# A change to a kernel

A Trainium2 kernel in raw Bass. Each change is traced through the code before it is run; then its result is given, and at the end why.

## The inputs

From the reference program:

~~~python
kernel_name = 'mk_macaron_d1_jaxref_r8_b83ca2'
~~~

The reference program's inputs, by name, type and shape:

~~~text
L0_attn_x: float32 [2, 1024, 256]
L0_attn_wq: float32 [256, 16, 128]
L0_attn_wk: float32 [256, 16, 128]
L0_attn_wv: float32 [256, 16, 128]
L0_attn_wo: float32 [16, 128, 256]
L0_ffn_gate_w: float32 [8, 256]
L0_ffn_w_up: float32 [704, 256]
L0_ffn_w_gate: float32 [704, 256]
L0_ffn_w_down: float32 [256, 704]
L0_ffn_up_A: float32 [8, 16, 256]
L0_ffn_up_B: float32 [8, 704, 16]
L0_ffn_gate_A: float32 [8, 16, 256]
L0_ffn_gate_B: float32 [8, 704, 16]
L0_ffn_down_A: float32 [8, 16, 704]
L0_ffn_down_B: float32 [8, 256, 16]
~~~

## The kernel

This version passes the check below. Parts that the changes do not touch are left out, as marked.

~~~python
from contextlib import ExitStack
import numpy as np
import concourse.bass as bass
from concourse import mybir
ALU = mybir.AluOpType
ACT = mybir.ActivationFunctionType
AX = mybir.AxisListType
F32 = mybir.dt.float32
F32R = mybir.dt.float32r
BF16 = mybir.dt.bfloat16
U32 = mybir.dt.uint32
I32 = mybir.dt.int32
ds = bass.ds
P = 128
BATCH, SEQ, D = 2, 1024, 256
TOKENS = BATCH * SEQ
TILES = TOKENS // P
SEQ_TILES = SEQ // P
KT = D // P
CHUNK = 512
CHUNKS = TOKENS // CHUNK
CT = CHUNK // P
HEADS, HD = 16, 128
PAIRS = HEADS // 2
EXPERTS, RANK, HIDDEN = 8, 16, 704
ER = EXPERTS * RANK
FULL = HIDDEN // P
TAIL = HIDDEN - FULL * P
HT = FULL + 1
# ... lines 30 to 48 left out
U, G, S0, S1, D1, D2, OUT0, OUT1 = range(8)
MASK_BANK, SPREAD_BANKS = S0, [S1, S0, S1, S0]
FIRST_MASK_BANK, FIRST_SPREAD_BANKS = D1, [D2, D1, D2, D1]
LN_BANKS = [(U, G), (S0, S1), (D1, D2), (OUT0, OUT1)]
LOGIT_BANKS = [U, G, D2, U]
TURNED_BANKS = [D1, D1, D1, OUT0]
T_BANK, PV_BANK = 4, 6
FIRST_PROJECTIONS = [U, S1, S0, D1]
MISC_BANKS = [1, 3, 7, 3, 7, 7, 7, 7]
UNITS = 4
STEPS = UNITS * SEQ_TILES
T_LAG, PV_LAG, OUT_LAG = 2, 5, 8
# ... lines 61 to 66 stand in the diff
DRAIN_SPLIT_AT, DRAIN_SPLITS = 3, EARLY_SPLITS
GROUPS_AT = [0, 1, 2, 3, 4, 6, 8, 10]
UNIT_GROUPS = 12
KINDS = ["v", "k", "q", "o"]
RAW_OF = {"k": 0, "q": 1, "v": 2, "o": 2}
def tile_groups(i):
    first = 1 - i % 2
    out = []
    while first <= i + 1 - i % 2:
        n = min(4, i + 2 - i % 2 - first)
        out.append((first, n))
        first += n
    return out
def build(nc, x_in, ffn_w, expand_w, attn_w, rope_w, out):
    with ExitStack() as ctx:
        def sem(name):
            return ctx.enter_context(nc.semaphore(name))
        def sbuf(stack, name, shape, dt=F32):
            return stack.enter_context(nc.sbuf_tensor(name, shape, dt))
# ... lines 86 to 88 left out
        ident = sbuf(ctx, "ident", [P, P])
# ... lines 90 to 96 left out
        ps = ctx.enter_context(nc.psum_tensor("ps", [P, 8, 512], F32))
# ... lines 98 to 132 left out
        with ExitStack() as st:
# ... lines 134 to 154 left out
            v_h = sbuf(st, "v_h", [P, BATCH, SEQ_TILES, 256], F32R)
            v_l = sbuf(st, "v_l", [P, BATCH, SEQ_TILES, 256], F32R)
            pT_h = [sbuf(st, f"pT_h{i}", [P, 6 + 2 * i, 256], F32R) for i in range(2)]
            pT_l = [sbuf(st, f"pT_l{i}", [P, 6 + 2 * i, 256], F32R) for i in range(2)]
            probs = [sbuf(st, f"probs{i}", [P, P * (SEQ_TILES - 3 + i)]) for i in range(4)]
            oB_h = sbuf(st, "oB_h", [P, 2, 256], F32R)
            oB_l = sbuf(st, "oB_l", [P, 2, 256], F32R)
            neg_max = sbuf(st, "neg_max", [P, 4])
            row_sum = sbuf(st, "row_sum", [P, 4])
            inv_sum = sbuf(st, "inv_sum", [P, 4])
# ... lines 165 to 170 stand in the diff
        expand_loaded = sem("expand_loaded")
        expand_ready = sem("expand_ready")
        w_high = sem("w_high")
# ... lines 174 to 178 left out
        xn_ready = sem("xn_ready")
        xn_turned = sem("xn_turned")
        xn_high = sem("xn_high")
        xnT_ready = sem("xnT_ready")
# ... lines 183 to 198 left out
        up_done = sem("up_done")
        gate_done = sem("gate_done")
        silu_done = sem("silu_done")
        gate_weighed = sem("gate_weighed")
# ... lines 203 to 216 left out
        x_updated = sem("x_updated")
# ... lines 218 to 237 left out
        pT_high = sem("pT_high")
        pT_ready = sem("pT_ready")
# ... lines 240 to 245 left out
        def need(eng, semaphore, count):
            if not isinstance(count, int) or count > 0:
                eng.wait_ge(semaphore, count)
        def low(eng, dst, src, high):
            return eng.tensor_tensor(dst, src, high.bitcast(F32), ALU.subtract)
        def logitsT(c):
            return (up_act, hid)[c // 2][0:EXPERTS, c % 2, :]
        def rope_low_part(eng, index, u, k):
            eng.wait_ge(proj_high, index + 1)
            h, l = ((k_h, k_l), (q_h, q_l))[k % 2]
            cols = slice(512 * (k // 2), 512 * (k // 2) + 512)
            low(eng, l[u % 2][:, cols], rot[:, k % 2], h[u % 2][:, cols]).then_inc(proj_ready, 1)
        def xn_of(c, f):
            if c % 2 == 0:
                return xn
# ... lines 261 to 267 stand in the diff
            return ds(CHUNK * c, CHUNK)
        def block_cols(n):
            return slice(0, BLOCK0) if n == 0 else slice(BLOCK0 + BLOCK * (n - 1), BLOCK0 + BLOCK * n)
# ... lines 271 to 273 left out
        def w_a(w, kt, gate):
            at = OFF_A + kt * 2 * ER + gate * ER
            return w[:, at:at + ER]
        def w_route(w, kt):
            at = OFF_ROUTE + kt * EXPERTS
            return w[:, at:at + P]
        def stage(g, m):
            return HT * g + m
        def unit_of(t):
            return t // SEQ_TILES, t % SEQ_TILES
        def tile_at(p, t):
            return (p, t) if t >= 0 else (p - 1, t + STEPS)
        def groups_before(p, t):
            u, i = unit_of(t)
            return UNITS * UNIT_GROUPS * p + UNIT_GROUPS * u + GROUPS_AT[i]
        def groups_through(p, t):
            return groups_before(p, t) + len(tile_groups(t % SEQ_TILES))
        def side_work(p, t, first, last):
            if t >= STEPS:
                return None
            u, i = unit_of(t)
            k = i // 2
            if i % 2 == 0:
                if u == UNITS - 1 and last:
                    return None
                return "proj", (u + 1) % UNITS, 4 * (UNITS * p + u + 1) + k, k
            if first and u == 0:
                return "v", 0, k, k
            if u % 2 == 1:
                if u == UNITS - 1 and last:
# ... lines 304 to 309 stand in the diff
            if t < ROPE_LAG:
                work = None if first else side_work(p - 1, t - ROPE_LAG + STEPS, False, False)
            else:
                work = side_work(p, t - ROPE_LAG, first, last)
            return work if work and work[0] == "proj" else None
        def tile_of_step(p, t, lag, first):
            q, s = tile_at(p, t - lag)
            return None if (first and t < lag) or t - lag >= STEPS else (q, s)
        def chunk_of_step(p, t, lag, first):
            tile = tile_of_step(p, t, lag, first)
# ... lines 320 to 337 left out
        def _(sp):
# ... lines 339 to 345 left out
            def load_pair(p):
                for kind, last, count in (("k", "k", p), ("q", "q", p), ("v", "o", p), ("o", "v", p + 1)):
                    sp.wait_ge(wa_ready[last], count)
# ... lines 349 to 360 left out
            sp.wait_ge(xn_turned, KT * (2 * CHUNKS - 1))
# ... lines 362 to 370 left out
            sp.wait_ge(scores_done, STEPS * PAIRS)
            load_expand()
            for c in range(CHUNKS - 1):
                sp.wait_ge(x_updated, 2 * (CHUNKS + c) + 2)
                sp.dma_start(out_view[c], chunk_tiles(c)).then_inc(stored, 16)
            for half in range(2):
                tiles = slice(CT // 2 * half, CT // 2 * half + CT // 2)
                sp.wait_ge(x_updated, 2 * (2 * CHUNKS - 1) + half + 1)
# ... lines 379 to 382 left out
        def _(pool):
            pool.memset(ident[:], 0.0).then_inc(consts_made, 1)
# ... lines 385 to 392 left out
            def layer_norm(n, k=0):
                pool.wait_ge(ln_var, n + 1)
                pool.tensor_tensor(rstd[:, k], var_eps[:, k], minus_half[:], ALU.pow).then_inc(ln_rstd, 1)
            def split_ffn(f, n):
                pool.wait_ge(w_high, SPLITS * f + n + 1)
                at = block_cols(n)
                low(pool, w_l[:, at], w_in[:, at], w_h[:, at]).then_inc(w_ready, 1)
# ... lines 400 to 406 left out
            def um_low_part(g, s):
                pool.wait_ge(um_high, 4 * g + s + 1)
                low(pool, um_l[:, g % 2, s], part_sum[:, s % 2], um_h[:, g % 2, s]).then_inc(um_low, 1)
            def hid_low_part(g, m, j):
                pool.wait_ge(hid_high, 2 * stage(g, m) + j + 1)
                low(pool, hid_l[:, j], hid[:, j], hid_h[:, j]).then_inc(hid_low, 1)
            def mixed_low_part(g, m):
                pool.wait_ge(mixed_high, stage(g, m) + 1)
                low(pool, mixed_l[:], mixed[:], mixed_h[:]).then_inc(mixed_low, 1)
# ... lines 416 to 455 left out
            def attention(p, first, last):
                for t in range(STEPS + (DRAIN_STEPS if last else 0)):
                    q, s = tile_at(p, t - 1)
                    if s < STEPS and not (first and t == 0):
                        n = P * (s % SEQ_TILES + 1)
                        pool.wait_ge(inv_done, STEPS * q + s + 1)
                        pool.nop(nofuse=True)
                        pool.tensor_scalar(probs[s % 4][:, 0:n], probs[s % 4][:, 0:n], inv_sum[:, s % 4:s % 4 + 1], 1.0,
                                           ALU.mult, ALU.mult).then_inc(probs_ready, 1)
                    side = side_work(p, t, first, last)
                    if side and side[0] == "proj":
                        rope_sin(side[2], side[3] // 2)
# ... lines 468 to 473 stand in the diff
                                layer_norm(2 * CHUNKS + c, c % 2)
                        if 0 <= t - STEPS - DRAIN_SPLIT_AT - 1 < DRAIN_SPLITS:
                            split_ffn(1, t - STEPS - DRAIN_SPLIT_AT - 1)
            ffn(0)
# ... lines 478 to 485 stand in the diff
            attention(PAIRS - 1, False, True)
            ffn(1)
        @block.scalar
        def _(act):
            def split_ffn(f, n):
                act.wait_ge(w_loaded[n], 16 * (f + 1))
                at = block_cols(n)
                act.activation(w_h[:, at], w_in[:, at], ACT.Copy).then_inc(w_high, 1)
# ... lines 494 to 501 stand in the diff
            def mask_high_part(g, bank):
                act.wait_ge(mask_turned, g + 1)
                act.activation(maskT_h[:], ps[:, bank, :], ACT.Copy).then_inc(mask_high, 1)
            def keep_spread(g, e, banks):
                act.wait_ge(spread_done, 4 * g + e + 1)
                act.activation(spread[:, g % 2, e], ps[:, banks[e], :], ACT.Copy).then_inc(spread_kept, 1)
# ... lines 508 to 520 left out
            def silu(g, m, j):
# ... lines 522 to 525 left out
                act.activation(up_act[0:rows, j], ps[0:rows, bank, :], ACT.Silu).then_inc(silu_done, 1)
# ... lines 527 to 541 left out
            def ffn_chunk(f, c):
                g = CHUNKS * f + c
                ahead = c < CHUNKS - 1
                for m in range(HT):
# ... lines 546 to 558 left out
                    else:
# ... lines 560 to 562 left out
                        if f == 0 and not ahead:
                            split_pair("q", 0)
                            act.wait_ge(mixed_used, stage(g, FULL))
# ... lines 566 to 619 left out
            def swap_halves(index, bank):
                act.wait_ge(proj_cos, index + 1)
                need(act, proj_sin, index)
                act.activation(swapped[0:64], ps[64:128, bank, :], ACT.Copy)
                act.activation(swapped[64:128], ps[0:64, bank, :], ACT.Copy).then_inc(proj_swapped, 1)
# ... lines 625 to 633 left out
            def attention(p, first, last):
                for t in range(STEPS + (DRAIN_STEPS if last else 0)):
                    tile = tile_of_step(p, t, T_LAG + 1, first)
                    if tile:
                        q, s = tile
                        i = s % SEQ_TILES
                        half = P * (i % 2)
                        for n, (slot, count) in enumerate(tile_groups(i)):
                            act.wait_ge(turned, groups_before(q, s) + n + 1)
                            bank = T_BANK + (GROUPS_AT[i] + n) % 2
# ... lines 644 to 649 stand in the diff
                    chunk = chunk_of_step(p, t, PV_LAG + 1, first)
                    if chunk:
                        u, c, index, _, _ = chunk
                        dst = oA_h[:, 256 * c:256 * c + 256] if u % 2 == 0 else oB_h[:, c % 2]
                        act.wait_ge(pv_done, index + 1)
                        act.activation(dst, ps[:, PV_BANK, 0:256], ACT.Copy).then_inc(o_high, 1)
                    side = side_work(p, t, first, last)
                    if side and side[0] == "v":
                        value_high(side[2], side[1], side[3], misc_bank(t))
                    if t < STEPS:
                        view, a, n = score_view(t % 2, t % SEQ_TILES)
                        act.wait_ge(max_done, STEPS * p + t + 1)
                        if not (first and t < 4):
                            act.wait_ge(turned, groups_through(*tile_at(p, t - 4)))
                        act.activation(probs[t % 4][:, 0:a * n].rearrange("p (a n) -> p a n", a=a), view, ACT.Exp,
                                       bias=neg_max[:, t % 4:t % 4 + 1], scale=-1.0,
# ... lines 666 to 674 stand in the diff
                            split_pair(kind, p + (kind != "o"))
                    if last:
                        for c in range(EARLY_NORMS):
                            if t == STEPS + TURN_AT[c] + 1:
                                layer_norm_high(2 * CHUNKS + c, c, LN_BANKS[c])
                        if 0 <= t - STEPS - DRAIN_SPLIT_AT < DRAIN_SPLITS:
                            if t == STEPS + DRAIN_SPLIT_AT:
                                act.wait_ge(scores_done, STEPS * PAIRS)
                            split_ffn(1, t - STEPS - DRAIN_SPLIT_AT)
            ffn(0)
            rope_high(1, 0, 1)
            swap_halves(2, FIRST_PROJECTIONS[2])
            act.wait_ge(out_done, 2 * CHUNKS)
            split_pair("v", 0)
            swap_halves(3, FIRST_PROJECTIONS[3])
# ... lines 690 to 695 left out
        def _(dve):
            def layer_norm_stats(n, c, k=0):
                for tt in range(CT):
                    tile_stats(c, tt, k, tt == CT - 1)
                aggregate(n, k)
            def tile_stats(c, tt, k, is_last):
                ins = dve.bn_stats(stats[:, k, tt, :], x_sb[:, ds(CT * c + tt, 1), :].rearrange("p a d -> p (a d)"))
                if is_last:
                    ins.then_inc(ln_stats, 1)
            def aggregate(n, k):
                dve.wait_ge(ln_stats, n + 1)
                dve.nop(nofuse=True)
                for tt in range(CT):
                    ins = dve.bn_aggr(mean_var[:, k, tt, :], stats[:, k, tt, :])
# ... lines 710 to 712 left out
            def layer_norm(n, c, k=0, dst=xn, ahead=0, tiles=range(CT)):
                if tiles[0] == 0:
                    dve.wait_ge(ln_rstd, n + 1)
                    need(dve, xn_turned, KT * (n - ahead))
                for tt in tiles:
                    ins = dve.tensor_scalar(dst[:, tt, :], x_sb[:, ds(CT * c + tt, 1), :].rearrange("p a d -> p (a d)"),
# ... lines 719 to 726 stand in the diff
            def router(f):
                steps = [ROUTE_CHAIN * f]
                def link(ins):
# ... lines 730 to 732 left out
                def of_batch(b):
                    return slice(b * SEQ_TILES, (b + 1) * SEQ_TILES)
                def logits(tile):
                    return ps[:, TURNED_BANKS[tile // CT], EXPERTS * tile:EXPERTS * tile + EXPERTS]
                def spread_over(v, b):
                    return v[:, None, 2 * b:2 * b + 2].to_broadcast([P, SEQ_TILES, 2])
                for n, tiles in enumerate((range(TILES - CT), range(TILES - CT, TILES))):
# ... lines 740 to 779 left out
            def update_x(g, c, banks=(0, 1)):
                for k in banks:
                    dve.wait_ge(out_done, 2 * g + (k + 1))
                    tiles = x_sb[:, ds(CT * c + 2 * k, 2), :].rearrange("p a d -> p (a d)")
                    dve.scalar_tensor_tensor(out=tiles, in0=ps[:, OUT0 + k, :], scalar=0.5, in1=tiles,
                                             op0=ALU.mult, op1=ALU.add).then_inc(x_updated, 1)
            def pad_mask(g, c):
                need(dve, mask_turned, g)
                dve.tensor_copy(cm_pad[:, :, 0:MASK_ROWS], cm[:, ds(CT * c, CT), :]).then_inc(cm_padded, 1)
            def mask_low_part(g, bank):
                dve.wait_ge(mask_high, g + 1)
                low(dve, maskT_l[:], ps[:, bank, :], maskT_h[:]).then_inc(mask_low, 1)
# ... lines 792 to 797 left out
            def weigh_gate(g, m, j):
# ... lines 799 to 802 left out
                if m < FULL:
                    if m > 0:
                        dve.wait_ge(hid_low, 2 * FULL * g + 2 * m - 1 + j)
                    dve.wait_ge(gate_done, 2 * FULL * g + 2 * m + j + 1)
                    dve.tensor_tensor(hid[:, j], ps[:, G, :], spread[:, g % 2, EX_C1 + j], ALU.mult)\
                        .then_inc(gate_weighed, 1)
                else:
                    dve.wait_ge(hid_low, 2 * FULL * g + 2 * m - 1 + j)
                    dve.wait_ge(up_done, 2 * x + j + 1)
                    dve.tensor_tensor(hid[0:TAIL, j], ps[TAIL:2 * TAIL, G, :], spread[TAIL:2 * TAIL, g % 2, EX_C1 + j],
                                      ALU.mult).then_inc(gate_weighed, 1)
            def hidden(g, m, j):
                rows = P if m < FULL else TAIL
                x = stage(g, m)
                dve.wait_ge(gate_weighed, 2 * x + j + 1)
                dve.wait_ge(silu_done, 2 * x + j + 1)
                dve.tensor_tensor(hid[0:rows, j], up_act[0:rows, j], hid[0:rows, j], ALU.mult).then_inc(hid_done, 1)
            def mix(g, m):
# ... lines 821 to 823 left out
                if m > 0:
                    dve.wait_ge(mixed_low, FULL * g + m)
# ... lines 826 to 828 left out
            def tail_hid_low(g, j):
                dve.wait_ge(hid_high, 2 * stage(g, FULL) + j + 1)
                low(dve, hid_h[TAIL:P, j], hid[0:TAIL, j], hid_h[0:TAIL, j]).then_inc(tail_low, 1)
            def tail_mixed_low(g):
                dve.wait_ge(mixed_high, stage(g, FULL) + 1)
                low(dve, mixed_h[TAIL:P], mixed[0:TAIL], mixed_h[0:TAIL]).then_inc(tail_low, 1)
            def dm_part(g, j):
                dve.wait_ge(hid_used, 2 * stage(g, FULL) + j + 1)
# ... lines 837 to 844 left out
            def dm_low_part(g):
                dve.wait_ge(dm_high, g + 1)
                low(dve, dm_l[:], part_sum[:, 0], dm_h[:]).then_inc(dm_low, 1)
# ... lines 848 to 852 left out
            def ffn_chunk(f, c):
# ... lines 854 to 856 left out
                for m in range(HT):
                    if ahead and m == 0:
                        pad_mask(g + 1, c + 1)
                    if norm and m == 2:
                        dve.wait_ge(x_updated, 2 * g)
# ... lines 862 to 885 left out
                    if m == FULL and f == 0 and not ahead:
                        split_pair("q", 0)
                        dve.wait_ge(rope_loaded, 16)
                        rope_cos(0, 0, FIRST_PROJECTIONS[0])
# ... lines 890 to 897 left out
                    if m == FULL:
                        tail_hid_low(g, 1)
                        tail_mixed_low(g)
                if not ahead:
                    if f == 0:
                        rope_sum(0, 0)
                        rope_cos(1, 1, FIRST_PROJECTIONS[1])
# ... lines 905 to 918 stand in the diff
                    dve.memset(cm_pad[:], 0.0)
                    for c in range(CHUNKS + 1):
                        if c < CHUNKS:
# ... lines 922 to 924 left out
                            layer_norm_stats(c, c, c % 2)
                        if c > 0:
                            layer_norm(c - 1, c - 1, (c - 1) % 2, xn_of(c - 1, 0), min(c - 1, 1))
                        if c > 1:
                            layer_norm_low(c - 2, c - 2, LN_BANKS[c - 2])
                else:
                    dve.wait_ge(y_added, 8 * PAIRS)
                    dve.nop(nofuse=True)
                    last = 2 * CHUNKS + EARLY_NORMS
                    layer_norm_stats(last, EARLY_NORMS, EARLY_NORMS % 2)
# ... lines 935 to 946 left out
            def rope_cos(index, k, bank):
                dve.wait_ge(proj_done, index + 1)
                need(dve, proj_ready, index - 1)
                dve.tensor_tensor(rot[:, k % 2], ps[:, bank, :], rope[:, 0, 512 * (k // 2):512 * (k // 2) + 512],
                                  ALU.mult).then_inc(proj_cos, 1)
            def rope_sum(index, k):
                dve.wait_ge(proj_cos, index + 1)
                dve.wait_ge(proj_sin, index + 1)
                dve.tensor_tensor(rot[:, k % 2], rot[:, k % 2], rot_sin[:], ALU.add).then_inc(proj_rot, 1)
# ... lines 956 to 959 left out
            def invert_sum(p, t, first):
                tile = tile_of_step(p, t, 1, first)
                if tile:
                    q, s = tile
                    dve.wait_ge(exp_done, STEPS * q + s + 1)
                    dve.reciprocal(inv_sum[:, s % 4:s % 4 + 1], row_sum[:, s % 4:s % 4 + 1]).then_inc(inv_done, 1)
            def norm_early(n, c, d):
                k = c % 2
                if d == STATS_AT[c]:
                    dve.wait_ge(y_added, 8 * PAIRS - (6, 4, 2)[c])
                    dve.nop(nofuse=True)
                for tt in range(CT):
                    if d == STATS_AT[c] + tt * STATS_STEP[c]:
                        tile_stats(c, tt, k, tt == CT - 1)
                if d == STATS_AT[c] + CT * STATS_STEP[c]:
                    aggregate(n, k)
                if d == NORM_AT[c]:
                    if c == 0:
                        dve.wait_ge(proj_ready, UNITS * 4 * PAIRS)
                        dve.wait_ge(scores_done, STEPS * PAIRS - SEQ_TILES)
                    elif c == 1:
                        dve.wait_ge(scores_done, STEPS * PAIRS)
# ... lines 982 to 987 stand in the diff
                    if y:
                        b, c, index, _ = y
                        tiles = x_sb[:, SEQ_TILES * b + 2 * c:SEQ_TILES * b + 2 * c + 2, :].rearrange("p a d -> p (a d)")
                        dve.wait_ge(y_done, index + 1)
                        need(dve, y_added, index - 3)
                        dve.tensor_tensor(tiles, ps[:, misc_bank(t - 1), :], tiles, ALU.add).then_inc(y_added, 1)
                    turn = rotation_to_end(p, t, first, last)
                    if turn:
# ... lines 996 to 1001 stand in the diff
                        dve.nop(nofuse=True)
                        dve.tensor_tensor_reduce(out=view, in0=view,
                                                 in1=causal[:, SEQ - a * n:].rearrange("p (a n) -> p a n", a=a),
                                                 scale=-SCALE, scalar=HUGE, op0=ALU.add, op1=ALU.min,
                                                 accum_out=neg_max[:, t % 4:t % 4 + 1]).then_inc(max_done, 1)
                    if first and t < 2:
# ... lines 1008 to 1026 stand in the diff
                    elif side:
                        value_low(side[2], side[1], side[3], misc_bank(t))
                    chunk = chunk_of_step(p, t, PV_LAG + 1, first)
                    if chunk:
                        u, c, index, _, _ = chunk
                        h, l = ((oA_h[:, 256 * c:256 * c + 256], oA_l[:, 256 * c:256 * c + 256]) if u % 2 == 0
                                else (oB_h[:, c % 2], oB_l[:, c % 2]))
                        dve.wait_ge(o_high, index + 1)
# ... lines 1035 to 1040 stand in the diff
                    if last:
# ... lines 1042 to 1053 stand in the diff
            attention(PAIRS - 1, False, True)
            ffn(1)
        @block.tensor
        def _(pe):
            def product(dst, w, x, start, stop, skip=False):
                pe.matmul(dst, w[0], x[0], start=start, stop=False, skip_group_check=skip)
                pe.matmul(dst, w[0], x[1], start=False, stop=False, skip_group_check=skip)
                return pe.matmul(dst, w[1], x[0], start=False, stop=stop, skip_group_check=skip)
            def xnT(kt, cols):
                return xnT_h[:, kt, cols], xnT_l[:, kt, cols]
            def layer_norm(n, src=xn, banks=(OUT0, OUT1)):
                pe.wait_ge(xn_ready, n + 1)
                for kt in range(KT):
                    if banks == (OUT0, OUT1):
                        need(pe, xnT_ready, KT * n - (KT - 1) + kt)
                    for tt in range(CT):
                        ins = pe.transpose(ps[:, banks[kt], P * tt:P * tt + P], src[:, tt, P * kt:P * kt + P], ident[:])
                    ins.then_inc(xn_turned, 1)
            def router_logits(f, c):
                pe.wait_ge(w_ready, SPLITS * f + 1)
                pe.wait_ge(xnT_ready, KT * (8 * f + c + 1))
                if c == 3:
                    pe.wait_ge(logitsT_kept, 4 * f + 1)
                for kt in range(KT):
                    product(ps[:, LOGIT_BANKS[c], :], (w_route(w_h, kt), w_route(w_l, kt)), xnT(kt, chunk_cols(c)), kt == 0, False)
                    ins = pe.matmul(ps[:, LOGIT_BANKS[c], :], w_route(w_l, kt), xnT_l[:, kt, chunk_cols(c)], start=False,
                                    stop=(kt == KT - 1))
                ins.then_inc(logitsT_done, 1)
            def turn_logits(f, chunks):
                for c in chunks:
                    pe.wait_ge(logitsT_kept, 4 * f + c + 1)
                    for tt in range(CT):
                        at = EXPERTS * (CT * c + tt)
                        ins = pe.transpose(ps[:, TURNED_BANKS[c], at:at + EXPERTS], logitsT(c)[:, P * tt:P * tt + P],
                                           ident[0:EXPERTS, 0:EXPERTS])
                ins.then_inc(logits_ready, 1)
            bank_user = {}
            def bank_free(bank):
                if bank in bank_user:
# ... lines 1093 to 1099 stand in the diff
                head, b, at = u % 2, u // 2, 512 * (k // 2)
                cols = slice(SEQ * b + at, SEQ * b + at + 512)
                bank_free(bank)
                bank_user[bank] = "proj", index
                for kt in range(KT):
                    w = (h[:, kt, HD * head:HD * head + HD], l[:, kt, HD * head:HD * head + HD])
                    ins = product(ps[:, bank, :], w, xnT(kt, cols), kt == 0, kt == KT - 1)
                ins.then_inc(proj_done, 1)
            def low_rank_products(g, c, gate):
                for kt in range(KT):
                    ins = product(ps[:, (S1, S0)[gate], :], (w_a(w_h, kt, gate), w_a(w_l, kt, gate)),
                                  xnT(kt, chunk_cols(c)), kt == 0, kt == KT - 1)
                ins.then_inc(low_rank, 1)
            def turn_mask(g, bank):
                pe.wait_ge(cm_padded, g + 1)
                for tt in range(CT):
                    ins = pe.transpose(ps[:, bank, P * tt:P * tt + P], cm_pad[:, tt, :], ident[:])
                ins.then_inc(mask_turned, 1)
            def spread_out(g, e, banks):
                if e < EX_C1:
                    pe.matmul(ps[:, banks[e], :], expand[:, e], maskT_h[:], start=True, stop=True).then_inc(spread_done, 1)
                else:
                    pe.wait_ge(spread_kept, 4 * g + e - 1)
                    pe.matmul(ps[:, banks[e], :], expand[:, e], maskT_h[:], start=True, stop=False)
                    pe.matmul(ps[:, banks[e], :], expand[:, e], maskT_l[:], start=False, stop=True).then_inc(spread_done, 1)
# ... lines 1125 to 1133 left out
            def down_a(g, m, j):
                if m < FULL:
                    pe.wait_ge(hid_low, 2 * FULL * g + 2 * m + j + 1)
                    ins = product(ps[:, D1 + j, :], (in_block(w_h, m, AT_DOWN_A), in_block(w_l, m, AT_DOWN_A)),
                                  (hid_h[:, j], hid_l[:, j]), m == 0, False)
                else:
                    pe.wait_ge(tail_low, 3 * g + j + 1)
                    pe.matmul(ps[:, D1 + j, :], in_block(w_h, m, TAIL_DOWN_A), hid_h[:, j], start=False, stop=False)
                    ins = pe.matmul(ps[:, D1 + j, :], in_block(w_l, m, TAIL_DOWN_A), hid_h[:, j], start=False, stop=True)
                ins.then_inc(hid_used, 1)
            def down(g, m):
                if m < FULL:
                    pe.wait_ge(mixed_low, FULL * g + m + 1)
                else:
                    pe.wait_ge(tail_low, 3 * g + 3)
                for tt in range(CT):
                    tok = slice(P * tt, P * tt + P)
                    dst = ps[:, OUT0 + tt // 2, D * (tt % 2):D * (tt % 2) + D]
# ... lines 1152 to 1169 left out
            def slot_a(f, c, m):
                g = CHUNKS * f + c
                if c < CHUNKS - 1:
                    if m == 1:
                        if f == 0 and c >= 2:
                            pe.wait_ge(xnT_ready, KT * (CHUNKS + c - 1))
# ... lines 1176 to 1181 left out
                if f == 0 and c > 0 and m == 4:
                    if c < CHUNKS - 1:
                        pe.wait_ge(um_raw, 4 * (g + 1) + 4)
                    else:
                        pe.wait_ge(xnT_ready, KT * (CHUNKS + c - 1))
# ... lines 1187 to 1200 left out
            def ffn_chunk(f, c):
                g = CHUNKS * f + c
                for m in range(HT):
                    x = stage(g, m)
                    if c > 0 or m > 0:
                        before = (g, m - 1) if m > 0 else (g - 1, FULL)
                    else:
                        before = None
                    if c == 0:
                        pe.wait_ge(w_ready, SPLITS * f + m + 2)
                    if m < FULL:
                        if before:
                            pe.wait_ge(silu_done, 2 * x if m > 0 else 2 * x - 2)
                            base(U, m, AT_UP, c)
                        lora(U, g, m, AT_LORA_UP, UM_UP).then_inc(up_done, 1)
                        if before:
                            if m == 0:
                                pe.wait_ge(silu_done, 2 * x)
                            pe.wait_ge(gate_weighed, 2 * x)
# ... lines 1220 to 1228 left out
                        pe.wait_ge(silu_done, 2 * x + 1)
# ... lines 1230 to 1232 left out
                        pe.wait_ge(gate_weighed, 2 * x + 1)
                        lora(G, g, m, AT_LORA_GATE, UM_GATE_STEP).then_inc(gate_done, 1)
                        slot_b(f, c, m)
                        if m == 1 and c > 0:
                            pe.wait_ge(x_updated, 2 * g)
                        if before:
                            down(*before)
                    else:
                        pe.wait_ge(gate_weighed, 2 * x)
# ... lines 1242 to 1249 left out
                        if last and f == 0:
                            pe.wait_ge(silu_done, 2 * x)
                            first_projection(0)
                        pe.wait_ge(silu_done, 2 * x + 1)
                        pe.wait_ge(gate_weighed, 2 * x + 1)
# ... lines 1255 to 1262 left out
            def ffn(f):
# ... lines 1264 to 1293 left out
                    ffn_chunk(f, c)
                last = first + CHUNKS - 1
                if f == 0:
# ... lines 1297 to 1304 stand in the diff
                    first_projection(3)
                down_b(last)
            def values(index, b, k, bank):
                bank_free(bank)
                for half in range(2):
                    tok = SEQ * b + P * (2 * k + half)
                    for kt in range(KT):
                        ins = product(ps[:, bank, 256 * half:256 * half + 256], xnT(kt, slice(tok, tok + P)),
                                      (wa_h["v"][:, kt, :], wa_l["v"][:, kt, :]), kt == 0, kt == KT - 1)
                ins.then_inc(v_done, 1)
                bank_user[bank] = "v", index
            def side(p, t, first, last):
                work = side_work(p, t, first, last)
                if not work:
                    return
                kind, what, index, k = work
                if kind == "proj":
                    if t >= STEPS - SEQ_TILES and k < 2:
                        pe.wait_ge(wa_ready["kq"[k % 2]], p + 2)
                    project(index, what, k, misc_bank(t))
                else:
                    if first and t < SEQ_TILES and k == 0:
                        pe.wait_ge(wa_ready["v"], 1)
                    if t >= STEPS - SEQ_TILES and k == 0:
                        pe.wait_ge(wa_ready["v"], p + 2)
                    values(index, what, k, misc_bank(t))
            def scores(p, t, first):
                u, i = unit_of(t)
                view, a, n = score_view(t % 2, i)
                if not (first and t < 2):
                    pe.wait_ge(exp_done, STEPS * p + t - 1)
                elif t == 1:
                    bank_free(FIRST_PROJECTIONS[2])
                if i in (4, 5):
                    bank_free(2 * (t % 2) + 1)
                if i % 4 == 0:
                    pe.wait_ge(proj_ready, 4 * (UNITS * p + u) + 2 + i // 2)
                for part_at in range(a):
                    dst = ps[:, 2 * (t % 2) + part_at, 0:n]
                    keys = slice(n * part_at, n * part_at + n)
                    rows = slice(P * i, P * i + P)
                    ins = product(dst, (q_h[u % 2][:, rows], q_l[u % 2][:, rows]),
                                  (k_h[u % 2][:, keys], k_l[u % 2][:, keys]), True, True)
                ins.then_inc(scores_done, 1)
            def turn(q, s):
                i = s % SEQ_TILES
                pe.wait_ge(probs_ready, STEPS * q + s + 1)
                if q == 0 and s == 0:
                    bank_free(FIRST_PROJECTIONS[3])
                for n, (slot, count) in enumerate(tile_groups(i)):
                    need(pe, pT_ready, groups_before(q, s) + n - 1)
                    bank = T_BANK + (GROUPS_AT[i] + n) % 2
                    for k in range(count):
                        kt = 2 * (i // 2) + 1 - (slot + k)
                        ins = pe.transpose(ps[:, bank, P * k:P * k + P], probs[s % 4][:, P * kt:P * kt + P], ident[:])
                    ins.then_inc(turned, 1)
# ... lines 1361 to 1366 stand in the diff
                    pe.wait_ge(v_ready, 4 * (2 * q + u // 2) + 4)
                head, b = u % 2, u // 2
                order = [1, 0] + list(range(2, 2 * c + 2))
                for slot in order:
                    kt = 2 * c + 1 - slot
                    w = tuple(v[:, b, kt, HD * head:HD * head + HD] for v in (v_h, v_l))
                    q = slice(P if slot == 0 else 0, 2 * P)
                    ins = product(ps[:, PV_BANK, q], w, (pT_h[c % 2][:, slot, q], pT_l[c % 2][:, slot, q]),
                                  slot == order[0], slot == order[-1], skip=True)
                ins.then_inc(pv_done, 1)
            def project_out(b, c, index, q, bank):
# ... lines 1378 to 1381 left out
                for half in range(2):
                    at = slice(256 * c + P * half, 256 * c + P * half + P)
                    for head in range(2):
                        o = ((oA_h[:, at], oA_l[:, at]) if head == 0 else
                             tuple(v[:, c % 2, P * half:P * half + P] for v in (oB_h, oB_l)))
                        ins = product(ps[:, bank, 256 * half:256 * half + 256], o,
# ... lines 1388 to 1404 stand in the diff
                        weigh(*chunk, first and chunk[0] == 0)
# ... lines 1406 to 1414 stand in the diff
                                pe.wait_ge(exp_done, STEPS * PAIRS)
                            if c == 2:
                                pe.wait_ge(pT_ready, UNITS * UNIT_GROUPS * PAIRS)
                            layer_norm(2 * CHUNKS + c, xn_of(c, 1), LN_BANKS[c])
# ... lines 1419 to 1424 left out
def pack_ffn(gate_w, w_up, w_gate, w_down, up_A, up_B, gate_A, gate_B, down_A, down_B):
    def by_kt(a):
        return a.reshape(KT, P, -1).transpose(1, 0, 2)
    def rows(a, m):
        if m < FULL:
# ... lines 1430 to 1434 left out
    down_a = down_A.reshape(ER, HIDDEN).T
# ... lines 1436 to 1457 left out
def rope_tables():
    half = HD // 2
# ... lines 1460 to 1491 left out
~~~

## The check

Each version is built for the chip and then run in the instruction-level simulator with its race detector on. The run must end, and the outputs must be finite and agree with the reference within bounds. A version can fail by a data race, a semaphore race, a deadlock, NaN or inf, wrong values, a read of memory that it has not written, or a refusal by the build. The simulator fills memory that was never written with NaN and refuses most reads of bytes that still belong to an earlier tile.

## Change 1, to the kernel above

~~~diff
--- before.py
+++ after.py
@@ -61,6 +61,7 @@
 ROPE_LAG = 2
 PAIR_SPLITS_AT = {"o": 7, "v": 17, "k": 21, "q": 23}
 DRAIN_STEPS = OUT_LAG + 1
+LAST_NORM_AT = 2
 EARLY_NORMS = 3
 STATS_AT, STATS_STEP = [-11, -6, 6], [1, 1, 0]
 NORM_AT, TURN_AT = [-1, 2, 7], [2, 3, 8]
@@ -165,6 +166,8 @@
         with ExitStack() as st:
             sbuf(st, "before_v", [P, FFN_COLS + 1536 + 8 * SEQ + 1024 + 2 * SEQ])
             xn_odd = sbuf(st, "xn_odd", [P, CT, D])
+            sbuf(st, "before_v1", [P, CT, D])
+            xn_last = sbuf(st, "xn_last", [P, CT, D])
         x_loaded = [sem(f"x_loaded{c}") for c in range(CHUNKS)]
         consts_made = sem("consts_made")
         w_loaded = [sem(f"w_loaded{i}") for i in range(SPLITS)]
@@ -261,7 +264,6 @@
             if f == 0:
                 return spread[:, 0, 0:2].rearrange("p a (b d) -> p (a b) d", d=D)
             return xn_odd
-        xn_last = probs[3][:].rearrange("p (a d) -> p a d", a=CT)
         def chunk_tiles(c):
             return x_sb[:, ds(CT * c, CT), :]
         def chunk_cols(c):
@@ -304,6 +306,8 @@
                     return None
                 return "v", (u // 2 + 1) % 2, 4 * (2 * p + u // 2 + 1) + k, k
             return None
+        def widest_next(t):
+            return t % SEQ_TILES == SEQ_TILES - 2
         def misc_bank(t):
             return MISC_BANKS[t % SEQ_TILES] if t < STEPS else MISC_BANKS[-1]
         def rotation_to_end(p, t, first, last):
@@ -468,6 +472,8 @@
                     turn = rotation_to_end(p, t, first, last)
                     if turn:
                         rope_low_part(pool, turn[2], turn[1], turn[3])
+                    if first and t == LAST_NORM_AT:
+                        layer_norm(2 * CHUNKS - 1)
                     if last:
                         for c in range(EARLY_NORMS):
                             if t == STEPS + STATS_AT[c] + CT * STATS_STEP[c] + 1:
@@ -478,8 +484,6 @@
             pool.wait_ge(rope_loaded, 16)
             for k in range(4):
                 rope_sin(k, k // 2)
-                if k == 2:
-                    layer_norm(2 * CHUNKS - 1)
             attention(0, True, False)
             for p in range(1, PAIRS - 1):
                 attention(p, False, False)
@@ -494,8 +498,8 @@
             def keep_logits(f, c):
                 act.wait_ge(logitsT_done, 4 * f + c + 1)
                 act.activation(logitsT(c), ps[0:EXPERTS, LOGIT_BANKS[c], :], ACT.Copy).then_inc(logitsT_kept, 1)
-            def layer_norm_high(n, c, banks=(OUT0, OUT1)):
-                for kt in range(KT):
+            def layer_norm_high(n, c, banks=(OUT0, OUT1), kts=range(KT)):
+                for kt in kts:
                     act.wait_ge(xn_turned, KT * n + (kt + 1))
                     act.activation(xnT_h[:, kt, chunk_cols(c)], ps[:, banks[kt], :], ACT.Copy)\
                         .then_inc(xn_high, 1)
@@ -644,6 +648,10 @@
                             act.activation(pT_h[i // 2 % 2][:, slot:slot + count, half:half + P],
                                            ps[:, bank, 0:P * count].rearrange("p (a b) -> p a b", a=count),
                                            ACT.Copy).then_inc(pT_high, 1)
+                    if 0 < t < STEPS and widest_next(t - 1):
+                        before = side_work(p, t - 1, first, last)
+                        if before:
+                            swap_halves(before[2], misc_bank(t - 1))
                     turn = rotation_to_end(p, t, first, last)
                     if turn:
                         rope_high(turn[2], turn[1], turn[3])
@@ -666,9 +674,9 @@
                                        accum_out=row_sum[:, t % 4:t % 4 + 1]).then_inc(exp_done, 1)
                     if first and t < 2:
                         rope_high(2 + t, 0, 2 + t)
-                    if first and t == 0:
-                        layer_norm_high(2 * CHUNKS - 1, CHUNKS - 1)
-                    if side and side[0] == "proj":
+                    if first and LAST_NORM_AT + 2 <= t < LAST_NORM_AT + 2 + KT:
+                        layer_norm_high(2 * CHUNKS - 1, CHUNKS - 1, (PV_BANK, PV_BANK), (t - LAST_NORM_AT - 2,))
+                    if side and side[0] == "proj" and not widest_next(t):
                         swap_halves(side[2], misc_bank(t))
                     for kind, at in PAIR_SPLITS_AT.items():
                         if t == at and (kind == "o" or not last):
@@ -719,8 +727,8 @@
                                             mean_var[:, k, tt, 0:1], rstd[:, k, tt:tt + 1], ALU.subtract, ALU.mult)
                 if tiles[-1] == CT - 1:
                     ins.then_inc(xn_ready, 1)
-            def layer_norm_low(n, c, banks=(OUT0, OUT1)):
-                for kt in range(KT):
+            def layer_norm_low(n, c, banks=(OUT0, OUT1), kts=range(KT)):
+                for kt in kts:
                     dve.wait_ge(xn_high, KT * n + (kt + 1))
                     low(dve, xnT_l[:, kt, chunk_cols(c)], ps[:, banks[kt], :], xnT_h[:, kt, chunk_cols(c)])\
                         .then_inc(xnT_ready, 1)
@@ -905,14 +913,12 @@
                     for j in range(2):
                         dm_part(g, j)
                     dm_sum(g)
-                    if f == 0:
-                        rope_low_part(dve, 0, 0, 0)
                     dm_low_part(g)
                     if f == 0:
+                        rope_sum(1, 1)
+                        rope_low_part(dve, 0, 0, 0)
+                        rope_low_part(dve, 1, 0, 1)
                         rope_cos(2, 2, FIRST_PROJECTIONS[2])
-                        rope_sum(1, 1)
-                        rope_low_part(dve, 1, 0, 1)
-                        rope_cos(3, 3, FIRST_PROJECTIONS[3])
                     update_x(g, c)
             def ffn(f):
                 if f == 0:
@@ -982,6 +988,15 @@
                     layer_norm(n, c, k, xn_of(c, 1), min(c, 1))
                 if d == TURN_AT[c] + 1:
                     layer_norm_low(n, c, LN_BANKS[c])
+            def turned_low(q, s):
+                i = s % SEQ_TILES
+                half = P * (i % 2)
+                for n, (slot, count) in enumerate(tile_groups(i)):
+                    dve.wait_ge(pT_high, groups_before(q, s) + n + 1)
+                    bank = T_BANK + (GROUPS_AT[i] + n) % 2
+                    low(dve, pT_l[i // 2 % 2][:, slot:slot + count, half:half + P],
+                        ps[:, bank, 0:P * count].rearrange("p (a b) -> p a b", a=count),
+                        pT_h[i // 2 % 2][:, slot:slot + count, half:half + P]).then_inc(pT_ready, 1)
             def attention(p, first, last):
                 for t in range(STEPS + (DRAIN_STEPS if last else 0)):
                     y = out_of_step(p, t, OUT_LAG + 1, first)
@@ -996,6 +1011,10 @@
                         rope_sum(turn[2], turn[3])
                     if t % 2 == 1:
                         invert_sum(p, t, first)
+                    tile = tile_of_step(p, t, T_LAG + 1, first)
+                    widest = t < STEPS and widest_next(t - 1)
+                    if tile and widest:
+                        turned_low(*tile)
                     if t < STEPS:
                         view, a, n = score_view(t % 2, t % SEQ_TILES)
                         dve.wait_ge(scores_done, STEPS * p + t + 1)
@@ -1008,19 +1027,10 @@
                         if t == 1:
                             rope_sum(3, 3)
                         rope_low_part(dve, 2 + t, 0, 2 + t)
-                    if first and t == 0:
-                        layer_norm_low(2 * CHUNKS - 1, CHUNKS - 1)
-                    tile = tile_of_step(p, t, T_LAG + 1, first)
-                    if tile:
-                        q, s = tile
-                        i = s % SEQ_TILES
-                        half = P * (i % 2)
-                        for n, (slot, count) in enumerate(tile_groups(i)):
-                            dve.wait_ge(pT_high, groups_before(q, s) + n + 1)
-                            bank = T_BANK + (GROUPS_AT[i] + n) % 2
-                            low(dve, pT_l[i // 2 % 2][:, slot:slot + count, half:half + P],
-                                ps[:, bank, 0:P * count].rearrange("p (a b) -> p a b", a=count),
-                                pT_h[i // 2 % 2][:, slot:slot + count, half:half + P]).then_inc(pT_ready, 1)
+                    if first and LAST_NORM_AT + 2 <= t < LAST_NORM_AT + 2 + KT:
+                        layer_norm_low(2 * CHUNKS - 1, CHUNKS - 1, (PV_BANK, PV_BANK), (t - LAST_NORM_AT - 2,))
+                    if tile and not widest:
+                        turned_low(*tile)
                     side = side_work(p, t, first, last)
                     if side and side[0] == "proj":
                         rope_cos(side[2], side[3], misc_bank(t))
@@ -1035,6 +1045,12 @@
                         low(dve, l, ps[:, PV_BANK, 0:256], h).then_inc(o_ready, 1)
                     if t % 2 == 0:
                         invert_sum(p, t, first)
+                    if first and t == LAST_NORM_AT - 1:
+                        dve.wait_ge(x_updated, 2 * CHUNKS)
+                        dve.nop(nofuse=True)
+                        layer_norm_stats(2 * CHUNKS - 1, CHUNKS - 1)
+                    if first and t == LAST_NORM_AT:
+                        layer_norm(2 * CHUNKS - 1, CHUNKS - 1, dst=xn_last)
                     for kind, at in PAIR_SPLITS_AT.items():
                         if t == at + 1 and (kind == "o" or not last):
                             split_pair(kind, p + (kind != "o"))
@@ -1042,12 +1058,9 @@
                         for c in range(EARLY_NORMS):
                             norm_early(2 * CHUNKS + c, c, t - STEPS)
             ffn(0)
+            rope_cos(3, 3, FIRST_PROJECTIONS[3])
             split_pair("v", 0)
             rope_sum(2, 2)
-            dve.wait_ge(x_updated, 2 * CHUNKS)
-            dve.nop(nofuse=True)
-            layer_norm_stats(2 * CHUNKS - 1, CHUNKS - 1)
-            layer_norm(2 * CHUNKS - 1, CHUNKS - 1, dst=xn_last)
             attention(0, True, False)
             for p in range(1, PAIRS - 1):
                 attention(p, False, False)
@@ -1093,7 +1106,7 @@
                     kind, index = bank_user[bank]
                     pe.wait_ge({"proj": proj_swapped, "v": v_ready, "o": y_added}[kind], index + 1)
                 elif bank == MISC_BANKS[-1]:
-                    pe.wait_ge(xnT_ready, KT * 2 * CHUNKS)
+                    pe.wait_ge(x_updated, 2 * CHUNKS)
             def project(index, u, k, bank):
                 kind = "kq"[k % 2]
                 h, l = wa_h[kind], wa_l[kind]
@@ -1297,8 +1310,10 @@
                     pe.wait_ge(xnT_ready, KT * (2 * CHUNKS - 1))
                     first_projection(1)
                     first_projection(2)
-                for j in range(2):
-                    down_a(last, FULL, j)
+                down_a(last, FULL, 0)
+                if f == 0:
+                    side(0, 0, True, False)
+                down_a(last, FULL, 1)
                 down(last, FULL)
                 if f == 0:
                     pe.wait_ge(dm_parts, 2 * last + 1)
@@ -1361,6 +1376,8 @@
             def weigh(u, c, index, q, s, first_unit):
                 pe.wait_ge(pT_ready, groups_through(q, s))
                 need(pe, o_ready, index)
+                if index == 0:
+                    pe.wait_ge(xnT_ready, KT * 2 * CHUNKS)
                 if first_unit:
                     pe.wait_ge(v_ready, c + 1)
                 elif c == 0 and u % 2 == 0:
@@ -1388,17 +1405,26 @@
                                       (wa_h["o"][:, head, :], wa_l["o"][:, head, :]), head == 0, head == 1)
                 ins.then_inc(y_done, 1)
                 bank_user[bank] = "o", index
+            def turn_last(kt):
+                pe.wait_ge(xn_ready, 2 * CHUNKS)
+                if kt > 0:
+                    pe.wait_ge(xnT_ready, KT * (2 * CHUNKS - 1) + kt)
+                for tt in range(CT):
+                    ins = pe.transpose(ps[:, PV_BANK, P * tt:P * tt + P], xn_last[:, tt, P * kt:P * kt + P], ident[:])
+                ins.then_inc(xn_turned, 1)
             def attention(p, first, last):
                 if not first:
                     bank_user.update({1: ("proj", 16 * p), 3: ("v", 8 * p + 1), 7: ("v", 8 * p + 3)})
                 for t in range(STEPS + (DRAIN_STEPS if last else 0)):
+                    widest = t < STEPS and widest_next(t - 1)
+                    tile = tile_of_step(p, t, T_LAG, first)
+                    if t < STEPS:
+                        scores(p, t, first)
                     if first and t == 0:
-                        side(p, t, first, last)
-                        scores(p, t, first)
-                        layer_norm(2 * CHUNKS - 1, xn_last)
-                    else:
-                        if t < STEPS:
-                            scores(p, t, first)
+                        side(p, 2, first, last)
+                    elif tile and widest:
+                        turn(*tile)
+                    if not (first and t in (0, 2)):
                         side(p, t, first, last)
                     chunk = chunk_of_step(p, t, PV_LAG, first)
                     if chunk:
@@ -1406,9 +1432,10 @@
                     y = out_of_step(p, t, OUT_LAG, first)
                     if y:
                         project_out(*y, misc_bank(t))
-                    tile = tile_of_step(p, t, T_LAG, first)
-                    if tile:
+                    if tile and not widest:
                         turn(*tile)
+                    if first and LAST_NORM_AT + 1 <= t < LAST_NORM_AT + 1 + KT:
+                        turn_last(t - LAST_NORM_AT - 1)
                     for c in range(EARLY_NORMS if last else 0):
                         if t == STEPS + TURN_AT[c]:
                             if c == 0:
~~~

### Trace

1. Hunks in order.
 - `LAST_NORM_AT = 2` is added.
 - `before_v1` and `xn_last` become sbuf tensors in the overlay stack of `xn_odd`; the `probs[3]` alias goes.
 - `widest_next(t)`: t%8==6.
 - Pool: `layer_norm(2*CHUNKS-1)` moves from the rope_sin preamble to the end of step 2.
 - Act: `layer_norm_high` gains `kts`; it now runs at t=4,5 on bank 6. `swap_halves` for t%8==6 moves to step t+1.
 - DVE: `layer_norm_low` gains `kts`. The end of ffn(0) is reordered, with `rope_cos(3)` after update_x. `turned_low` is factored out and runs before the max at t%8==7. Stats move to t=1, normalise to t=2, low to t=4,5.
 - PE: `bank_free` for bank 7 waits on `x_updated`. `side(0,0)` sits between the two `down_a` calls. `weigh` gains an `xnT_ready` wait. `turn_last` runs at t=3,4. `side(p,2)` is issued at t=0.

2. How are steps matched to side work in pair 0? `side_work(0,t,True,..)`: for even t in unit 0, "proj" with u=1, index 4+k. For odd t with first and u==0, ("v",0,k,k). So t=0 is proj index 4 on bank 1, t=1 is v 0 on bank 3, t=2 is proj 5 on bank 3, t=3 is v 1 on bank 7, t=4 is proj 6 on bank 7. MISC_BANKS is [1,3,7,3,7,7,7,7], so t=2 is bank 7 and t=3 is bank 3. Corrected list: t0 bank 1, t1 bank 3, t2 bank 7, t3 bank 3, t4 to t7 bank 7.

3. PE order: ffn(0) tail issues first projections 1 and 2, `down_a(last,FULL,0)`, `side(0,0)` into bank 1, `down_a(…,1)`, `down`, `first_projection(3)`, `down_b`. Then attention: t=0 scores(0) into bank 0 (score bank 2*(t%2)), then `side(0,2)` into bank 7. t=1: scores(1) in bank 2, v0 in bank 3. t=2: scores(2), no side, turn(0). This keeps the order proj 4, proj 5, v0, so proj_done counts stay in order.

4. Is bank 1 (G) free at side(0,0)? `bank_free(1)` finds no user (first projections use banks U=0, S1=3, S0=2, D1=4, if registered), and bank 1 is not MISC_BANKS[-1], so no wait there. G's last readers include the tail `weigh_gate` reads, which read ps[TAIL:2*TAIL, G]. The PE printed `pe.wait_ge(gate_weighed, 2 * x + 1)` in the last-stage branch, and `down_a(last,FULL,0)` waits `tail_low >= 3g+1`. The j=1 read increments gate_weighed to 2x+2. FULL-stage reads use gate rows packed in G; is the j=1 read done? `down_a(..,FULL,0)` waits tail_low 3g+1, from `tail_hid_low(g,0)`, whose DVE position is in left-out lines. For m==FULL and j=1, both `up_done` waits address G, so j=1's product may land in G after j=0 is weighed. The DVE queue is in order: weigh j=1 could precede or follow tail_hid_low(0). The printed line `tail_hid_low(g, 1)` comes after the left-out lines. However, the printed PE tail holds `first_projection(1)` and its `xnT_ready` wait of KT*(2*CHUNKS-1)=14, which concerns norm 6. Also `hid_high 2*stage+1` is an Act event for j=0 only.

5. What else orders the G read? first_projection(2) writes bank S0 and first_projection(1) S1. If first_projection(0) waits silu_done 2x to reuse U, U is still needed by nothing in the tail. `tail_hid_low(g,0)` waits hid_high for j=0; the DVE order in lines 890 to 897 is not shown. A typical order weighs gate 1 before it, since hid_high j=0 is awaited; the unseen lines decide. No fault is established here.

6. Does proj 4 have its inputs at that point? `project` reads xnT columns for unit 1: b = u//2 = 0, at = 0, so chunk 0 (columns 0 to 511), normalised early. Unit 1, k=1: also at 0. k//2=1 reaches columns 512 to 1023, chunk 1. Weights wa_h["k"], unit 1 head 1: the same pair weights that first_projection used. The last chunk (3, columns 1536 to 2047, batch 1) is first needed by unit u=2,3 at k≥2. Projections for u=2 are issued at unit 1: steps 12 and 14, after t=5. Values of batch 1 in pair 0: u%2==1, unit 1, b=(0+1)%2=1, t=9..15; k=2,3 cover tokens 1024+512 onward, at t=13,15. Readiness: the weigh wait `index == 0` on xnT_ready 16.

7. When does weigh index 0 issue? PV_LAG=5, chunk c=0 ends at s=1, so t=6 on PE. xnT_ready 16 is made by DVE at t=5. PV_BANK 6 was used by turn_last at t=3,4, so weigh at 6 waits for its last reader. Writes at t=3: bank 6 = OUT0. OUT0 was last read by update_x(g,c) k=0; turn_last waits `xn_ready 8`, which DVE raises at t=2 after stats that waited x_updated 8. That closes the bank. kt=1 waits xnT_ready 15, raised by the DVE low at t=4 for kt=0, which itself follows Act's high. Also closed.

8. Does this form a cycle? PE t=4: scores(4), side(4) in bank 7, turn(2), then turn_last(1) waits xnT_ready 15, made at DVE t=4. DVE t=4 needs scores_done 5, issued earlier at PE t=4, then xn_high 15, from Act t=4 after exp(4). Act at t=4 waits max_done 5 (DVE t=4, before low) and `turned, groups_through(tile_at(0,0))`, issued at PE t=2. Act's layer_norm_high(kt 0) waits xn_turned 15, at PE t=3. Fine. DVE t=4 then does turned_low of tile s=1 (lag 3), waiting pT_high from Act t=4, which waits turned of tile 1 at PE t=3. Fine.

9. Pool: `layer_norm(7)` at t=2 waits ln_var 8, from DVE aggregate at the end of t=1. Before it in pool t=2: probs for s=1 wait inv_done 2, and DVE t=1 odd inverts tile 0 while t=2 even inverts tile 1 (at the end of DVE t=2, before the layer_norm). rope_sin(5) waits proj_swapped, whose projection is from PE t=0. DVE t=2 layer_norm waits ln_rstd 8 from pool t=2, whose earlier items need inv_done 2, issued before on DVE. Side work in DVE t=2 (`rope_cos(5)`) needs `proj_ready >= 4`: proj_ready low parts 2 and 3 come from DVE t=0,1. Turn at pool t=2: `rotation_to_end` with ROPE_LAG 2 gives proj 4, waiting proj_high 5 from Act t=2; Act needs DVE rope_sum(4) at DVE t=2 start. Fine.

10. stats/mean_var slot k=0 reuse: `layer_norm_stats(7, 3)` uses k=0; the earlier user was norm 6, whose aggregation and normalise ran earlier in DVE order, before update_x, and DVE waits x_updated 8 ahead of the new stats. layer_norm(7) waits `need(xn_turned, 14)`. Closed.

11. bank 7 at t=0: `side(p,2)` `bank_free(7)` waits x_updated 8, both banks. DVE raises it in update_x after `rope_cos(2)`, which needs first_projection(2), issued earlier on PE, and `need(proj_ready,1)`, from `rope_low_part(0)` before it. `rope_cos(2)` writes rot[:,0] after low part 0 has read it: need proj_ready 1. `rope_sum(1,1)` needs proj_sin 2, from Pool; rope_sin uses the single rot_sin buffer, with its wait in left-out lines. `rope_low_part(1)` waits proj_high 2, from Act `rope_high(1,0,1)` after ffn(0). Does Act reach that without update_x? Act's ffn tail contains dm_high and mixed parts, fed by DVE dm_sum earlier. Then `rope_high(1)` precedes `act.wait_ge(out_done, 16)`. proj_high 2 does not need update_x. `dm_low_part` precedes rope_sum(1), so down_b proceeds independently. `rope_cos(2)` moves after low part 1; it needs proj_done 3, on PE ahead of down_a.

12. `rope_cos(3)`: index 3 waits proj_done 4, `need(proj_ready, 2)`. Low parts 0 and 1 are both done in ffn. first_projection(3) writes bank D1=4; it was issued after down; it is at ps D1 after the dm parts. Act `swap_halves(2)` waits proj_cos 3 and proj_sin 2; `swap_halves(3)` waits proj_cos 4. DVE `rope_cos(3)` precedes split_pair("v"), whose Act half is issued before swap 3. `rope_sum(2)` needs proj_sin 3, Pool after swapped(2). Closed.

13. Side(0,0)'s reader chain: Act t=0 `swap_halves(4)` waits proj_cos 5, from DVE t=0. DVE `rope_cos(4)` needs proj_ready 3 from low part 2 at t=0. Act rope_high(2) is in t=0 before swap. proj_done counting: PE order first_projection(1),(2), then side(0,0) index 4 BEFORE `first_projection(3)`. project increments proj_done unnumbered, so side(0,0) makes proj_done 4, while it is projection index 4. The fourth increment then comes from index 4's product, not index 3's. DVE `rope_cos(3)` waits `proj_done >= 4` and reads FIRST_PROJECTIONS[3] = bank 4 (D1), which first_projection(3) has not yet necessarily filled.

14. Does another wait cover it? DVE precedes rope_cos(3) by update_x(7), which waits out_done 16, issued by `down_b(last)` after first_projection(3) on PE. Matmuls complete in program order per the Trainium skill's tensor-engine page, so down_b's last increment implies first_projection(3) has landed. That is why rope_cos(3) was moved after update_x.

15. Would Pool or others use proj_done? Pool's `rope_sin` reads `swapped`, after proj_swapped. Act's swap waits proj_cos. So of these only rope_cos reads proj_done. rope_cos(4) waits 5, reached by both. Does a checker object? All increments come from one engine, in order, and DVE's observed clock already covers out_done; the wait 4 is met by a fixed increment (index 4's), so it is single-valued.

16. Bank users: first_projection(3)'s bank 4 is transposed into by turn(0), guarded by `bank_free(FIRST_PROJECTIONS[3])` = proj_swapped 4. Bank 3 at t=1: v0 writes bank 3; user proj 1, proj_swapped 2. Bank 2 scores(1): bank_free proj_swapped 3. PE t=1 waits that; DVE rope_cos(2) is before update_x. Bank 0 scores(0): first projection 0's swap; scores(0) waits proj_ready 2, which follows rope 0. Closed.

17. The t%8==7 reordering: at PE t=7 scores(7), turn(5), then side. turn needs probs_ready 6 from pool t=6. DVE t=7 turned_low(tile 4) before max; waits pT_high from Act t=7's start, from turned at PE t=6. `turn(5)` at PE 7 waits pT_ready of groups two earlier, tile 4, supplied by DVE t=7 before max, needing scores_done not at all. No cycle. Act t=7 swap_halves(t=6 proj) comes before rope_high; it waits proj_cos from DVE t=6. Pool rope_sin(t=6) waits for the swap at Act t=7 start, and DVE t=8 rope_sum needs it. Pool t=6 ends with rope_sin and then the rope_low_part of projection 6; before that come probs(5). Pool t=7 probs(6) needs inv of DVE t=7 start; not circular. Bank 7 at PE t=7: side v 3 waits proj_swapped 8, from Act t=7 before exp(7). Act's swap waits only proj_cos and proj_sin. Closed.

18. `xn_last` bytes: offset is before_v + xn_odd + before_v1, each [4,256] fp32 = 4 KiB; it overlays v_h and its neighbours by design, at offset 8 KiB beyond xn_odd's start if before_v ends at v_h's start. v_h is 2*8*256*4 = 16 KiB, i.e. [batch, tile, 256] of 1 KiB per tile. xn_odd sits at 0 to 4 KiB, before_v1 at 4 to 8, xn_last at 8 to 12 KiB, which is batch 1 tiles 0 to 3. value writes for batch 1 begin at t=9; batch 0 (0 to 8 KiB) at t=1 to 7. xn_last is read by turn_last at t=3,4. The batch-1 high write at Act t=9 follows PE's v_done at t=9, after turn_last. xn_last's writes at DVE t=2 lie over earlier ffn buffers or nothing; DVE follows ffn(0)'s out_done. The name before_v1 (batch-1 half) fits this layout.

19. Weighing. The strongest suspicion, proj_done 4 met by projection 4, closes on update_x's out_done wait ahead of rope_cos(3). The riskiest remaining access is side(0,0)'s write into bank G while the DVE may still read the j=1 tail gate, resting on left-out lines 890 to 897. No printed line shows a fault. The forecast is a pass.

Verdict before the run: it passes the check (chance of passing: 73 in 100).

### Result

The version failed with a data race.

~~~text
PsumBankConflict: PSUM bank conflict (core 0): DVE READ(ps) and the earlier PE WRITE(ps) both use PSUM bank 1, partitions 64-95, and nothing orders them: the earlier instruction is PE instruction #1201 and engine DVE is only synchronized with PE instructions through #1182.
Prior Instruction I-12196 :  PE Matmult out=[dt.float32@ps_set+512:[[4096, 128], [1, 512]]] in=[dt.float32r@xnT_l_set+2048:[[4096, 128], [1, 512]], dt.float32r@wk_h_set+384:[[512, 128], [1, 128]]] start_tensor_calc=False stop_tensor_calc=False tile_size=(128, 128) tile_position=(0, 0) 
Current Instruction I-6439 : DVE TensorTensor wait:S[up_done]>=48 out=[dt.float32@hid_set+512:[[1024, 64], [1, 512]]] in=[dt.float32@ps_set+262656:[[4096, 64], [1, 512]], dt.float32@spread_set+265728:[[4096, 64], [1, 512]]] op=AluOpType.mult  update:S[gate_weighed]++1
~~~

## Trying a fix

PE instruction #1201 is a matmul of `side(0, 0, True, False)`, writing `MISC_BANKS[0]`, bank 1, which is `G`. DVE I-6439 is `weigh_gate` for g=3, m=FULL, j=1: it waits `up_done` 48 and reads `ps[TAIL:2 * TAIL, G, :]`. PE had passed only `gate_weighed` 2x+1 = 47, x = 23; `down_a(last, FULL, 0)` waits `tail_low` 10, which covers j=0. `bank_free(1)` finds no user. Moving the side call before `down_a(last, FULL, 1)` lost the cover of `tail_low` 11. Step 4 asked this but left it open. The silu for j=1 likely reads rows 0:TAIL of the same bank. PE must wait for both counts, 48. Waiting at the call keeps the projection between the two products, where the change put it.

~~~diff
--- before.py
+++ after.py
@@ -1313,4 +1313,6 @@
                 down_a(last, FULL, 0)
                 if f == 0:
+                    pe.wait_ge(silu_done, 2 * stage(last, FULL) + 2)
+                    pe.wait_ge(gate_weighed, 2 * stage(last, FULL) + 2)
                     side(0, 0, True, False)
                 down_a(last, FULL, 1)
~~~

Both waits cover the last readers of bank 1 in the first feed-forward part, and their increments need only `up_done` 48 and earlier PE work, so a deadlock is unlikely. Later increments of either semaphore come in the second feed-forward part, well after these waits. What remains is a second fault hidden behind the first: the bytes of `xn_last`, bank 6 under `turn_last`, or the reordered waits of steps t%8==7. These chains close on the printed lines. Chance of passing: 84 in 100.

The patched version passed the check.

The run confirms that both waits close the race and that nothing else fails the check; the patched version was not run on a chip. By the printed lines the `gate_weighed` wait orders the reported pair; the `silu_done` wait was guessed at left-out lines, and neither wait was tested alone. The forecast's "need only `up_done` 48 and earlier PE work" omits the printed `hid_low` wait, here 40. Projection 4 loses its overlap with those reads; after `down_a(last, FULL, 1)` would also do.

## Why change 1 failed

A PE write into a PSUM bank needs an order after every earlier read by another engine in the same bank and quadrant, whichever half of the work the read serves. In the passing kernel `side` came after `down_a(..., 1)` and `down`, whose `tail_low` counts follow the second half's read through `hid_done` and `hid_high`.

A chip is exposed too: by the Trainium skill's PSUM page, a TensorE write that meets a VectorE read in one bank and quadrant raises PSUM_COLLISION with wrong data, and an earlier projection would overwrite the gate values.

The trace in hindsight. Step 4 found the right bank and the right pair. Step 5 let it go: "A typical order weighs gate 1 before it, since hid_high j=0 is awaited; the unseen lines decide." That order was assumed. `hid_high` for j=0 comes from Act and says nothing of gate 1.

The test was which awaited increment covers the j=1 read, and no step compared the old place of `side` with the new one. Step 19 named this access as the riskiest, yet forecast a pass on left-out lines.

The `proj_done` worry of steps 13 and 14 was not reported, and that order passes unchanged in the patched version. Step 3's "so proj_done counts stay in order" is false, as step 13 shows: projection 4 is now issued before `first_projection(3)`. Steps 11 and 14 also miscount `out_done`: this `update_x` has g = 3, so it and Act's `2 * CHUNKS` wait reach 8, not 16; the ordering argument stands.

To carry over. When a PE write into a PSUM bank is moved earlier past waits, list the bank's last readers for every half and find, for each, a wait before the new place whose count cannot be reached until that reader has completed. A count that covers the first half need not cover the second.
